# A change to a kernel

A Trainium2 kernel in raw Bass. Each change is traced through the code before it is run; then its result is given, and at the end why.

## The inputs

From the reference program:

~~~python
kernel_name = 'mk_sandwich_d1_jaxref_r8_7156fe'
_drawn_inputs = setup_inputs
def setup_inputs(seed: int=0):
    np.random.seed(seed)
    _w = jnp.asarray
    def _L0_attn_setup():
        import jax, jax.numpy as jnp
        import numpy as np
        N_EMBD = 128
        N_HEAD = 16
        HEAD_SIZE = 64
        LN_EPS = 0.001
        key = jax.random.key(seed)
        ks = jax.random.split(key, 7)
        B, S, D, H, E = (4, 256, N_EMBD, N_HEAD, HEAD_SIZE)
        x = jax.random.normal(ks[0], (B, S, D), dtype=jnp.float32)
        scale = 1.0 / np.sqrt(D)
        Wq = jax.random.normal(ks[1], (H, D, E), dtype=jnp.float32) * scale
        Wk = jax.random.normal(ks[2], (H, D, E), dtype=jnp.float32) * scale
        Wv = jax.random.normal(ks[3], (H, D, E), dtype=jnp.float32) * scale
        Wo = jax.random.normal(ks[4], (H * E, D), dtype=jnp.float32) * scale
        gamma = jnp.ones((D,), dtype=jnp.float32)
        beta = jnp.zeros((D,), dtype=jnp.float32)
        return {'x': x, 'Wq': Wq, 'Wk': Wk, 'Wv': Wv, 'Wo': Wo, 'gamma': gamma, 'beta': beta}
    _L0_attn_in = _L0_attn_setup()
    def _L0_ffn_setup():
        import jax, jax.numpy as jnp
        import numpy as np
        S, B, H, F, E, K = (256, 4, 128, 512, 8, 2)
        key = jax.random.key(seed)
        k1, k2, k3, k4 = jax.random.split(key, 4)
        scale_h = 1.0 / np.sqrt(H)
        scale_f = 1.0 / np.sqrt(F)
        return {'x': jax.random.normal(k1, (S, B, H), dtype=jnp.float32), 'router_w': jax.random.normal(k2, (H, E), dtype=jnp.float32) * scale_h, 'w1': jax.random.normal(k3, (E, H, F), dtype=jnp.float32) * scale_h, 'w2': jax.random.normal(k4, (E, F, H), dtype=jnp.float32) * scale_f}
    _L0_ffn_in = _L0_ffn_setup()
    _d = {'L0_attn_x': _L0_attn_in['x'], 'L0_attn_Wq': _L0_attn_in['Wq'], 'L0_attn_Wk': _L0_attn_in['Wk'], 'L0_attn_Wv': _L0_attn_in['Wv'], 'L0_attn_Wo': _L0_attn_in['Wo'], 'L0_attn_gamma': _L0_attn_in['gamma'], 'L0_attn_beta': _L0_attn_in['beta'], 'L0_ffn_router_w': _L0_ffn_in['router_w'], 'L0_ffn_w1': _L0_ffn_in['w1'], 'L0_ffn_w2': _L0_ffn_in['w2']}
    _x0 = _d['L0_attn_x']
    _d['L0_attn_x'] = jax.random.normal(jax.random.fold_in(jax.random.key(seed), 1), (16, 256, 128), dtype=_x0.dtype)
    del _x0
    return _d
def setup_inputs(seed=0):
    import zlib
    import numpy as np
    out = dict(_drawn_inputs(seed))
    spreads = {'L0_attn_gamma': (1.0, 0.2), 'L0_attn_beta': (0.0, 0.1)}
    factors = {}
    for name, (base, spread) in spreads.items():
        noise = np.random.default_rng([zlib.crc32(name.encode()), seed]).standard_normal(out[name].shape)
        drawn = base * np.exp(spread * noise) if base else spread * noise
        out[name] = jnp.asarray(drawn.astype(out[name].dtype))
    for name, factor in factors.items():
        out[name] = (out[name] * factor).astype(out[name].dtype)
    return out
~~~

## The kernel

This version passes the check below. Parts that the changes do not touch are left out, as marked.

~~~python
from contextlib import ExitStack
import concourse.bass as bass
from concourse import mybir
ALU = mybir.AluOpType
ACT = mybir.ActivationFunctionType
F32 = mybir.dt.float32
F32R = mybir.dt.float32r
BF16 = mybir.dt.bfloat16
U32 = mybir.dt.uint32
I32 = mybir.dt.int32
AX_X = mybir.AxisListType.X
P = 128
# ... lines 13 to 15 left out
def sandwich_kernel(nc, x, wq, wk, wv, wo, gamma, beta, router_w, w1, w2, out):
    B, S, D = x.shape
    H, _, E = wq.shape
    NE, _, F = w1.shape
    T = S // P
    NP = H // 2
# ... lines 22 to 35 left out
    REC = D + 4
    C_ID, C_GATE = D, D + 1
    UNUSED = TILES - K * N // ROWS
    assert (D, E, T, NP, F) == (P, P // 2, 2, 8, 512) and NT % GT == 0
    x_tiles = x.rearrange("b (p t) d -> b p t d", p=P)
    sent = nc.dram_tensor("sent_rows", ((NE + 1) * CAP, REC), F32, kind="Internal").ap()
    back = nc.dram_tensor("expert_rows", (K * N + (NE + UNUSED) * ROWS, D), F32, kind="Internal").ap()
    back_groups = back[0:K * N, :].rearrange("(r g b p t) d -> r g p b t d", r=K, g=NG, p=P, t=T)
    out_groups = out.rearrange("(g b) (p t) d -> g p b t d", g=NG, p=P)
    with ExitStack() as ctx:
# ... lines 46 to 50 left out
        def sem(name):
            if name not in sems:
                sems[name] = ctx.enter_context(nc.semaphore(name))
            return sems[name]
# ... lines 55 to 60 left out
        wo_sb = sb("wo_sb", [P, NP, D])
# ... lines 62 to 64 left out
        w2_sb = sb("w2_sb", [P, NE, NF, D])
        rw_sb = sb("rw_sb", [P, NE])
        gamma_t = sb("gamma_t", [P, T, D])
        beta_t = sb("beta_t", [P, T, D])
# ... lines 69 to 74 left out
        x_in = sb("x_in", [P, T, D])
        x_res = sb("x_res", [P, T, D])
        xn = sb("xn", [P, T, D])
        xn_res = sb("xn_res", [P, T, D])
# ... lines 79 to 89 left out
        hT = sb("hT", [P, 2, S])
        shift = sb("shift", [P, 2, GT])
        x1 = sb("x1", [P, NT, D])
        att = sb("att", [P, T, D])
        z1 = sb("z1", [P, T, D])
        z2 = sb("z2", [P, T, D])
        z3 = sb("z3", [P, T, D])
# ... lines 97 to 100 left out
        xf = sb("xf", [P, T, D])
        rec = [sb(f"rec{r}", [P, T, REC]) for r in range(K)]
        xfT = sb("xfT", [P, S])
# ... lines 104 to 114 left out
        before = sb("before", [P, 2 * T * NE])
# ... lines 116 to 123 left out
        earlier = sb("earlier", [P, P], BF16)
# ... lines 125 to 145 left out
        got = sb("got", [P, RING, 2, REC])
        gT = wv_hi[:].rearrange("p (s i r) -> p s i r", s=2, i=2)
        w1_e = wqk_hi[:].rearrange("p i c -> p (i c)").rearrange("p (s i f) -> p s i f", s=2, i=2)
        hidT = sb("hidT", [P, 2, NF, ROWS])
        yo = v_sb[:].rearrange("p t c -> p (t c)")[:, 0:RING * ROWS].rearrange("p (k t d) -> p k t d", k=RING, t=2)
        zz = w1_in[:].rearrange("p e f -> p (e f)").rearrange("p (s r k d) -> p s r k d", s=4, r=K, k=GT)
        zn = hidT[:, 0].rearrange("p c r -> p (c r)").rearrange("p (s k d) -> p s k d", s=2, k=GT)
        y_out = sb("y_out", [P, 2, GT, D])
        SC = [ctx.enter_context(nc.psum_tensor(f"SC{n}", [P, 2, 512], F32)) for n in range(2)]
        PT0, PT1O, M, A = (bank(n) for n in ("PT0", "PT1O", "M", "A"))
        O = PT1O[:, S:2 * S]
        LATE_Q, EARLY_Q = slice(0, S), slice(S, S + P)
        qk_mm, qk_sb = sem("qk_mm"), sem("qk_sb")
        s_mm = sem("s_mm")
        mx = sem("mx")
        exp_done = sem("exp_done")
        rc, nrm = sem("rc"), sem("nrm")
        t0_mm, t1_mm = sem("t0_mm"), sem("t1_mm")
        pt0_sb, pt1_sb = sem("pt0_sb"), sem("pt1_sb")
        pv_mm, o_sb = sem("pv_mm"), sem("o_sb")
        got_ld = [sem(f"got_ld{k}") for k in range(RING)]
        back_st = [sem(f"back_st{k}") for k in range(RING)]
        zz_ld = [sem(f"zz_ld{k}") for k in range(4)]
        out_st = [sem(f"out_st{k}") for k in range(2)]
        v_mm, v_done = sem("v_mm"), sem("v_done")
        wq_ld = [sem(f"wq_ld{g}") for g in range(2)]
        wk_ld = [sem(f"wk_ld{g}") for g in range(2)]
        w1_in_f, w1_hi_f, w1_lo_f = (w[:].rearrange("p e f -> p (e f)") for w in (w1_in, w1_hi, w1_lo))
        W1_BATCHES = 2
        W1_SLICE = NE * F // (NP * W1_BATCHES)
        block = ctx.enter_context(nc.Block())
        out_bank, rows_bank = A[:, 0:2 * D], PT0[:, 0:ROWS]
# ... lines 178 to 183 stand in the diff
                for b in range(B + LAG):
                    body(b)
            return run
        def half_cols(g):
            return slice(g * H * E // 2, (g + 1) * H * E // 2)
        def there(b, back=0):
            return not isinstance(b, int) or 0 <= b - back < B
        STEPS = NP // 2
        def v_turn(b, u):
            if u == STEPS - 1:
                return (0, 0, 4 * b + 5) if there(b, -1) else None
            return ((1, 0, 4 * b + 2), (0, 1, 4 * b + 3), (1, 1, 4 * b + 4))[u]
        def is_last(b):
            return isinstance(b, int) and b == B - 1
        def at(b, n, size):
            return slice(b * n, b * n + size) if isinstance(b, int) else bass.ds(b * n, size)
        @block.sync
        def _(sp):
            sp.dma_start(x_in[:], x_tiles[0]).then_inc(sem("x_in_ld"), 16)
            def load_qk(g):
                hs = slice(8 * g, 8 * g + 8)
                for i, (src, loaded) in enumerate(((wq, wq_ld[g]), (wk, wk_ld[g]))):
                    sp.dma_start(wqk_in[:, i, half_cols(g)].rearrange("p (h e) -> p h e", h=8),
                                 src[hs].rearrange("h d e -> d h e")).then_inc(loaded, 16)
            load_qk(0)
            sp.dma_start(wv_in[:].rearrange("p (h e) -> p h e", h=H),
                         wv.rearrange("h d e -> d h e")).then_inc(sem("wv_ld"), 16)
            load_qk(1)
            sp.dma_start(wo_sb[:], wo.rearrange("(c p) d -> p c d", p=P)).then_inc(sem("wo_ld"), 16)
            for t in range(T):
                sp.dma_start(gamma_t[:, t, :], gamma.rearrange("(a d) -> a d", a=1).broadcast_to([P, D]))\
                    .then_inc(sem("gb_ld"), 16)
                sp.dma_start(beta_t[:, t, :], beta.rearrange("(a d) -> a d", a=1).broadcast_to([P, D]))\
                    .then_inc(sem("gb_ld"), 16)
            sp.dma_start(rw_sb[:], router_w).then_inc(sem("ffn_ld"), 16)
# ... lines 219 to 291 left out
        def _(pe):
            mm = nc.tensor.matmul
            def x_transpose(b):
                pe.wait_ge(sem("xn_done"), b + 1)
                for t in range(T):
                    last = nc.tensor.transpose(M[:, t * P:(t + 1) * P], xn[:, t, :], ident[:])
# ... lines 298 to 300 left out
            def product3(dst, a_hi, a_lo, b_hi, b_lo, start=True):
                mm(dst, a_hi, b_hi, start=start, stop=False, skip_group_check=True)
                mm(dst, a_hi, b_lo, start=False, stop=False, skip_group_check=True)
                return mm(dst, a_lo, b_hi, start=False, stop=True, skip_group_check=True)
            def qk_proj(c, dst=M):
                cs = slice(c * P, (c + 1) * P)
                for i in range(2):
                    last = product3(dst[:, i * S:(i + 1) * S], wqk_hi[:, i, cs], wqk_lo[:, i, cs],
                                    xt_hi[:], xt_lo[:], start=(i == 0))
                last.then_inc(qk_mm, 1)
            def v_proj(t, half_of_heads):
                cols = slice(half_of_heads * 512, half_of_heads * 512 + 512)
                ts = slice(t * P, (t + 1) * P)
                product3(M[:, :], xt_hi[:, ts], xt_lo[:, ts], wv_hi[:, cols], wv_lo[:, cols]).then_inc(v_mm, 1)
            def scores(par):
                heads = [(k, slice(k * E, (k + 1) * E)) for k in range(2)]
                for k, r in heads:
                    mm(SC[par][:, k, LATE_Q], qk[r, par, 0, P:S], qk[r, par, 1, :], start=True, stop=False,
                       skip_group_check=True)
                for k, r in heads:
                    mm(SC[par][:, k, EARLY_Q], qk[r, par, 0, 0:P], qk[r, par, 1, 0:P], start=False, stop=False,
                       skip_group_check=True)
            def masks(par):
                for k in range(2):
                    last = mm(SC[par][:, k, P:S + P], ident_bf[:], mask[:].rearrange("p n t -> p (n t)"),
                              start=False, stop=True, skip_group_check=True)
                last.then_inc(s_mm, 1)
            def pv(c, par):
                for t, src, cols in ((0, pT0, slice(par * S, (par + 1) * S)),
                                     (1, pT1, slice(par * S + P, (par + 1) * S))):
                    for k in range(2):
                        h = 2 * c + k
                        last = mm(PT1O[k * E:(k + 1) * E, cols], v_sb[:, t, h * E:(h + 1) * E], src[:, par, k, :],
                                  start=(t == 0), stop=(t == 1), skip_group_check=True)
                return last
            def pv_two(c):
# ... lines 337 to 348 stand in the diff
                for k in range(2):
                    last = nc.tensor.transpose(PT1O[:, par * S + k * P:par * S + (k + 1) * P], prob[:, slot, k, 2, :],
                                               ident[:])
                last.then_inc(t1_mm, 1)
                for k in range(2):
                    nc.tensor.transpose(PT0[:, k * S:k * S + P], prob[:, slot, k, 0, :], ident[:])
                    last = nc.tensor.transpose(PT0[:, k * S + P:(k + 1) * S], prob[:, slot, k, 1, :], ident[:])
                last.then_inc(t0_mm, 1)
            def rows_transpose(dst, r):
                pe.wait_ge(sem("xf_done"), r + 1)
# ... lines 359 to 369 stand in the diff
            pe.wait_ge(sem("wqk_lo"), 2)
            qk_proj(0)
            qk_proj(1, PT0)
            pe.wait_ge(sem("mask_ok"), 1)
            pe.wait_ge(qk_sb, 1)
            scores(0)
            pe.wait_ge(qk_sb, 2)
            scores(1)
            masks(0)
            masks(1)
            pe.wait_ge(sem("wv_ok"), 1)
            pe.wait_ge(sem("wo_ld"), 16)
            def step(b, u):
                k = STEPS * b + u
                p = 2 * k
                c = 2 * u
                more = u < STEPS - 1 or there(b, -1)
                if u == 1 and there(b, 2):
                    pe.wait_ge(pt0_sb, p - 2)
                    rows_transpose(PT0, b - 2)
                if more:
                    if k >= 1:
                        pe.wait_ge(v_done, 4 * b + 1 + u)
                    if u == STEPS - 1:
                        pe.wait_ge(sem("xt_split"), b + 2)
                    if k == 1:
                        pe.wait_ge(sem("wqk_lo"), 4)
                    qk_proj((c + 2) % NP)
                if k >= 1:
                    pe.wait_ge(nrm, p - 1)
                    if k >= 2:
                        pe.wait_ge(o_sb, k - 1)
                        pe.wait_ge(pt0_sb, p - 2)
                    if u == 1 and there(b, 2):
                        pe.wait_ge(sem("xfT_sb"), b - 1)
                    p_transpose(p - 2)
# ... lines 406 to 417 stand in the diff
                if k >= 2:
# ... lines 419 to 424 stand in the diff
                if more:
# ... lines 426 to 433 stand in the diff
                if k >= 1:
                    pe.wait_ge(nrm, p)
# ... lines 436 to 441 stand in the diff
                        pe.wait_ge(qk_sb, p + 4)
                    v_proj(turn[0], turn[1])
                if k >= 1:
                    pe.wait_ge(pt0_sb, p)
                    pe.wait_ge(pt1_sb, p)
                    pe.wait_ge(v_done, 4 * b if u == 0 else 4 * b + 2 if u < 3 else 4 * b + 4)
                    pv_two((c - 2) % NP)
                if more:
                    pe.wait_ge(qk_sb, p + 4)
                    pe.wait_ge(exp_done, p + 1)
                    scores(0)
                    pe.wait_ge(exp_done, p + 2)
                    scores(1)
                    masks(0)
                    masks(1)
            def batch(b):
                if not there(b):
                    for j in range(NP):
                        closing(b, j)
                        epilogue_tile(b, j)
                    return
                for u in range(STEPS):
                    step(b, u)
                if is_last(b):
                    end = NP * B
                    pe.wait_ge(nrm, end - 1)
                    pe.wait_ge(pt0_sb, end - 2)
                    pe.wait_ge(o_sb, STEPS * B - 1)
                    p_transpose(end - 2)
                    first_rows()
                    pe.wait_ge(nrm, end)
                    pe.wait_ge(pt0_sb, end - 1)
                    pe.wait_ge(pt1_sb, end - 1)
                    p_transpose(end - 1)
                    pe.wait_ge(exp_done, end)
                    up(0, 0)
            def closing(b, j):
# ... lines 479 to 484 stand in the diff
                    pv_two(NP - 2)
                if b == B and j == 1:
# ... lines 487 to 496 stand in the diff
            def rows_before(r, dst, fresh):
                pe.wait_ge(sem("sel_ok"), r + 1)
                if r:
                    pe.wait_ge(sem("before_sb"), r)
                groups = [(0, [(earlier, 0)]), (1, [(earlier, 1), (ones_bf, 0)]), (2, [(ones_bf, 0), (ones_bf, 1)])]
                for g, terms in groups:
                    for n, (lhs, t) in enumerate(terms):
                        last = mm(dst[:, g * NE:(g + 1) * NE], lhs[:], sel_bf[:, t, :],
                                  start=(fresh and g == 0), stop=(n == len(terms) - 1), skip_group_check=True)
                last.then_inc(sem("before_mm"), 1)
            w2f = w2_sb[:].rearrange("p e c d -> p (e c d)")
            assert F == NF * D
            def experts(first, n):
                return list(nc.values_load_multi_w_load_instructions(
                    expert_of[0:1, at(first, 1, n)], engines=[mybir.EngineType.PE], min_val=0,
                    max_val=(NE - 1) * F,
                    skip_runtime_bounds_check_because="the table's entries are clamped to the last expert")[1])
            def rows_T(n, k, it, dst):
                pe.wait_ge(got_ld[k], 16 * (it + 1))
                if not (isinstance(n, int) and n < 2):
                    pe.wait_ge(sem("g_split"), n)
                for t in range(2):
                    last = nc.tensor.transpose(dst[:, t * P:(t + 1) * P], got[:, k, t, 0:D], ident[:])
                last.then_inc(sem("gT_mm"), 1)
            def up(n, s):
                pe.wait_ge(sem("w1_e"), n + 1)
                pe.wait_ge(sem("g_split"), n + 1)
                if not (isinstance(n, int) and n < 2):
                    pe.wait_ge(sem("gelu"), 2 * n - 2)
                for c in range(NF):
                    fs = slice(c * P, (c + 1) * P)
# ... lines 528 to 532 left out
            def down(n, s, e):
                pe.wait_ge(sem("gelu"), 2 * n + 2)
                if isinstance(n, int) and n == 0:
                    pe.wait_ge(sem("att_done"), B)
# ... lines 537 to 539 left out
                for t in range(2):
                    for c in range(NF):
                        last = mm(out_bank[:, t * D:(t + 1) * D], hidT[:, s, c, t * P:(t + 1) * P],
                                  w2_e[:, c * D:(c + 1) * D], start=(t == 0 and c == 0), stop=(c == NF - 1),
                                  skip_group_check=True)
                last.then_inc(sem("out_mm"), 1)
            def ahead_step(it, k):
# ... lines 547 to 549 left out
                if isinstance(n, int) and n == 0:
                    pe.wait_ge(pt0_sb, NP * B)
# ... lines 552 to 559 left out
            def first_rows():
                pe.wait_ge(sem("w1_ok"), NP * W1_BATCHES)
# ... lines 562 to 564 left out
                rows_T(0, 0, 0, M[:, 0:ROWS])
                rows_T(1, 1, 0, M[:, ROWS:2 * ROWS])
            def epilogue_tile(b, j):
                n = (b - B) * NP // 2 + j // 2
# ... lines 569 to 581 left out
            for g in range(NG):
# ... lines 583 to 585 left out
                for r in range(K):
                    last = mm(sum_bank[g % 4][:], ident[:], zz[:, g % 4, r].rearrange("p t d -> p (t d)"),
# ... lines 588 to 590 left out
        def _(dve):
# ... lines 592 to 600 left out
            def normalise(kind, dst, src, tiles):
                for t in range(tiles):
                    last = v.tensor_scalar(dst[:, t, :], src[:, t, :], mv[kind][:, t, 0:1], rstd[kind][:, t:t + 1],
# ... lines 604 to 616 left out
            def maxima(p):
                par = p % 2
                dve.wait_ge(s_mm, p + 1)
                v.tensor_reduce(nmax[:, par, 1, :], SC[par][:, :, EARLY_Q], AX_X, ALU.max, negate=True)
                v.tensor_reduce(nmax[:, par, 0, :], SC[par][:, :, LATE_Q], AX_X, ALU.max, negate=True).then_inc(mx, 1)
            def normalise_pair(p):
                slot, par = p % 4, p % 2
                dve.wait_ge(exp_done, p + 1)
                v.reciprocal(rden[:, par], den[:, par]).then_inc(rc, 1)
                dve.wait_ge(rc, p + 1)
                v.tensor_tensor(prob[:, slot, :, 1:3, :], prob[:, slot, :, 1:3, :],
                                rden[:, par, 0, :].unsqueeze(2).unsqueeze(3).broadcast_to([P, 2, 2, P]), ALU.mult)
                v.tensor_tensor(prob[:, slot, :, 0, :], prob[:, slot, :, 0, :],
                                rden[:, par, 1, :].unsqueeze(2).broadcast_to([P, 2, P]), ALU.mult).then_inc(nrm, 1)
            def pT1_copy(p):
                par = p % 2
                dve.wait_ge(t1_mm, p + 1)
                v.tensor_copy(pT1[:, par], PT1O[:, par * S:(par + 1) * S].rearrange("p (k s) -> p k s", k=2))\
                    .then_inc(pt1_sb, 1)
            def qk_low(g):
                cs = half_cols(g)
                for i, scale in enumerate((float(E) ** -0.5, 1.0)):
                    dve.wait_ge(sem("wqk_h"), 2 * g + i + 1)
                    v.scalar_tensor_tensor(wqk_lo[:, i, cs], wqk_in[:, i, cs], scale, wqk_hi[:, i, cs].bitcast(F32),
                                           ALU.mult, ALU.subtract).then_inc(sem("wqk_lo"), 1)
            dve.wait_ge(sem("rstd_x"), 1)
            normalise("x", xn, x_in, T).then_inc(sem("xn_done"), 1)
            qk_low(0)
            x_split(0)
            dve.wait_ge(sem("wv_h"), 1)
            v.tensor_tensor(wv_lo[:], wv_in[:], wv_hi[:].bitcast(F32), ALU.subtract).then_inc(sem("wv_ok"), 1)
            def step(b, u):
                p = 2 * (STEPS * b + u)
                first = p == 0
                maxima(p)
# ... lines 652 to 659 stand in the diff
                if first:
                    qk_low(1)
# ... lines 662 to 679 stand in the diff
                if u == 0:
                    if there(b, 2):
                        router(b - 2, 1)
                    if there(b, 3):
                        counts_copy(b - 3, True)
                        dispatch(b - 3)
# ... lines 686 to 693 stand in the diff
                    if there(b, -1):
                        dve.wait_ge(v_mm, 4 * b + 4)
# ... lines 696 to 703 stand in the diff
            def batch(b):
                if there(b):
                    for u in range(STEPS):
                        step(b, u)
                    if is_last(b):
                        normalise_pair(NP * B - 1)
                        pT1_copy(NP * B - 2)
                        first_splits()
                    return
                for j in range(NP):
                    if b == B and j == 0:
                        pT1_copy(NP * B - 1)
                        counts_copy(B - 3, True)
                    if b == B:
                        if j == 1:
                            attended(b - 1)
                            attention_stats(b - 1)
                        if j == 2:
                            first_norm(b - 1)
                        if j == 3:
                            second_stats(b - 1)
                        if j == 5:
                            finish(b - 1)
                            router(B - 1, 0)
                    if not (b == B + 1 and j == 0):
                        router(b - 2, j)
                    if b == B and j == 0:
                        dispatch(B - 3)
                    if j == NP - 1:
                        dispatch(b - 2)
                    if j == 6:
                        counts_copy(b - 2, False)
                    if b == B + 1 and j == NP - 1:
                        late_table(0)
                    n = (b - B) * NP // 2 + j // 2
                    if n == 0 and j == 0:
                        w1_at[:] = experts(2, RING)
                    if j % 2 == 0:
                        tile_step(n, n, w1_at[n])
            def counts_copy(r, attending):
                dve.wait_ge(sem("before_mm"), r + 1)
                v.tensor_copy(before[:, 0:(T + 1) * NE], before_out(attending)).then_inc(sem("before_sb"), 1)
            def over_e(a):
                return a.unsqueeze(2).broadcast_to([P, T, NE])
            def router(r, j):
                if j == 0:
                    rows = x1[:, at(r, T, T), :]
                    dve.wait_ge(sem("x1_done"), r + 1)
                    for t in range(T):
                        v.bn_stats(stat["f"][:, t, :], rows[:, t, :])
                    dve.drain()
                    moments("f", T).then_inc(sem("mv_f"), 1)
                if j == 1:
                    rows = x1[:, at(r, T, T), :]
                    dve.wait_ge(sem("rstd_f"), r + 1)
                    if not (isinstance(r, int) and r == 0):
                        dve.wait_ge(sem("rec_ok"), r)
                    for t in range(T):
                        q = v.tensor_scalar(xf[:, t, :], rows[:, t, :], mv["f"][:, t, 0:1],
# ... lines 763 to 769 stand in the diff
                    v.tensor_tensor(lg[:], logits, over_e(rmax[:]), ALU.subtract).then_inc(sem("lg_done"), 1)
                if j == 4:
                    dve.wait_ge(sem("rexp"), r + 1)
                    v.tensor_reduce(rsum[:], ex[:], AX_X, ALU.add)
                    dve.drain()
                    v.reciprocal(rrs[:], rsum[:])
                    dve.drain()
                    v.tensor_tensor(pr[:], ex[:], over_e(rrs[:]), ALU.mult)
                    dve.drain()
                    for t in range(T):
                        v.max(top[:, t, :], pr[:, t, :])
                    dve.drain()
                    for t in range(T):
                        v.max_index(topi[:, t, :], top[:, t, :], pr[:, t, :])
                if j == 5:
                    dve.drain()
                    v.tensor_copy(topf[:], topi[:])
                    dve.drain()
                    for k in range(K):
                        v.tensor_tensor(sel[k][:], iota_e[:], over_e(topf[:, :, k]), ALU.is_equal)
                    dve.drain()
                    v.tensor_tensor(sel_bf[:], sel[0][:], sel[1][:], ALU.add).then_inc(sem("sel_ok"), 1)
                if j == 6:
                    if not (isinstance(r, int) and r == 0):
                        dve.wait_ge(sem("sent_st"), 16 * K * T * r)
                    for k in range(K):
                        v.tensor_copy(rec[k][:, :, C_GATE], top[:, :, k])
                        v.tensor_copy(rec[k][:, :, C_ID].bitcast(I32), ids[:, k, :])
            def dispatch(r):
                dve.drain()
                v.tensor_scalar(ids[:], ids[:], float(S), None, ALU.add)
                v.tensor_tensor(place[:], before[:, 0:T * NE].rearrange("p (t e) -> p t e", t=T),
                                base[:].unsqueeze(1).broadcast_to([P, T, NE]), ALU.add)
                dve.drain()
                v.tensor_tensor(base[:], base[:], before[:, T * NE:(T + 1) * NE], ALU.add)
                for k in range(K):
                    v.tensor_tensor(picked[:, k], place[:], sel[k][:], ALU.mult)
                dve.drain()
                v.tensor_reduce(slot_f[:], picked[:], AX_X, ALU.add)
                dve.drain()
                v.tensor_copy(slot[:], slot_f[:]).then_inc(sem("slot_ok"), 1)
            def x_stats(b):
                dve.wait_ge(sem("x_in_ld"), 16 * b + 16)
                layer_stats("x", x_in, T, b + 1)
            def x_normalise(b):
                dve.wait_ge(sem("rstd_x"), b + 1)
                dve.wait_ge(sem("xn_kept"), b)
                normalise("x", xn, x_in, T).then_inc(sem("xn_done"), 1)
            def attended(b):
                dve.wait_ge(sem("wo_mm"), b + 1)
                v.tensor_tensor(att[:], xn_res[:], A[:, 0:T * D].rearrange("p (t d) -> p t d", t=T), ALU.add)\
                    .then_inc(sem("att_done"), 1)
            def attention_stats(b):
                dve.wait_ge(sem("att_done"), b + 1)
                layer_stats("a", att, T, b + 1)
            def first_norm(b):
                dve.wait_ge(sem("rstd_a"), b + 1)
                normalise("a", z1, att, T).then_inc(sem("z1_done"), 1)
                if is_last(b):
                    dve.drain()
                    v.tensor_tensor(z2[:], z1[:], gamma_t[:], ALU.mult)
                    dve.drain()
                    v.tensor_tensor(z2[:], z2[:], beta_t[:], ALU.add).then_inc(sem("z2_done"), 1)
            def second_stats(b):
                dve.wait_ge(sem("z2_done"), b + 1)
                layer_stats("z", z2, T, b + 1)
            def finish(b):
                dve.wait_ge(sem("rstd_z"), b + 1)
                normalise("z", z3, z2, T).then_inc(sem("z3_done"), 1)
                if is_last(b):
                    dve.drain()
                    dve.wait_ge(sem("x_res_ld"), 16 * B)
                    v.tensor_tensor(x1[:, at(b, T, T), :], x_res[:], z3[:], ALU.add).then_inc(sem("x1_done"), 1)
            dve.wait_ge(sem("consts_ok"), 1)
            v.tensor_copy(base[:], base0[:])
            def count_tiles(round_up):
                v.tensor_tensor(cnt_f[:], base[0:1, :], base0[0:1, :], ALU.subtract)
                dve.drain()
                v.tensor_scalar(cnt_i[:], cnt_f[:], float(round_up), None, ALU.add)
            def to_float():
                v.tensor_scalar(cnt_i[:], cnt_i[:], ROWS.bit_length() - 1, None, ALU.logical_shift_right)
                dve.drain()
                v.tensor_copy(n_tiles[:], cnt_i[:])
            def spans(n, per_expert):
# ... lines 854 to 935 left out
            def first_splits():
                dve.wait_ge(sem("gT_mm"), 2)
                for n in range(2):
                    split_rows(n, n, M[:, n * ROWS:(n + 1) * ROWS])
# ... lines 940 to 958 left out
            for g in range(NG + 2):
                if g < NG:
                    o = f"o{g % 2}"
                    dve.wait_ge(sem("z_sum"), g + 1)
                    for t in range(GT):
                        v.bn_stats(stat[o][:, t, :], sum_bank[g % 4][:, t * D:(t + 1) * D])
# ... lines 965 to 984 left out
        def _(act):
            a = nc.scalar
            def xt_copy(b):
                act.wait_ge(sem("xt_mm"), b + 1)
                a.activation(xt_st[:].rearrange("d (p t) -> d t p", t=T), M[:, 0:S].rearrange("d (t p) -> d t p", t=T),
                             ACT.Copy).then_inc(sem("xt_st"), 1)
            def qk_copy(p, src=M):
                act.wait_ge(qk_mm, p + 1)
                a.activation(qk[:, p % 2], src[:].rearrange("p (i s) -> p i s", i=2), ACT.Copy).then_inc(qk_sb, 1)
            def exps_early(p, k):
                slot, par = p % 4, p % 2
                act.wait_ge(mx, p + 1)
                return a.activation(prob[:, slot, k, 0, :], SC[par][:, k, EARLY_Q], ACT.Exp,
                                    bias=nmax[:, par, 1, k:k + 1], accum_out=den[:, par, 1, k:k + 1])
            def exps_late(p, k):
                slot, par = p % 4, p % 2
                act.wait_ge(mx, p + 1)
                return a.activation(prob[:, slot, k, 1:3, :].rearrange("p n t -> p (n t)"), SC[par][:, k, LATE_Q],
                                    ACT.Exp, bias=nmax[:, par, 0, k:k + 1], accum_out=den[:, par, 0, k:k + 1])
# ... lines 1004 to 1006 left out
            def v_copy(n, t, half_of_heads):
                act.wait_ge(v_mm, n)
                a.activation(v_sb[:, t, half_of_heads * 512:half_of_heads * 512 + 512], M[:], ACT.Copy)\
                    .then_inc(v_done, 1)
            def o_copy(k):
                act.wait_ge(pv_mm, k)
                a.activation(hT[:].rearrange("c n (t p) -> c n t p", t=T), PT1O[:].rearrange("c (n p t) -> c n t p", n=2, t=T),
                             ACT.Copy).then_inc(o_sb, 1)
            def xfT_copy(src, r):
                act.wait_ge(sem("xfT_mm"), r + 1)
                a.activation(xfT[:], src[:, 0:S], ACT.Copy).then_inc(sem("xfT_sb"), 1)
            def router_exp(r):
                act.wait_ge(sem("lg_done"), r + 1)
                a.activation(ex[:], lg[:], ACT.Exp).then_inc(sem("rexp"), 1)
            def records(r):
                if r:
                    act.wait_ge(sem("sent_st"), 16 * K * T * r)
                for k in range(K):
                    last = a.activation(rec[k][:, :, 0:D], xf[:], ACT.Copy)
                last.then_inc(sem("rec_ok"), 1)
            def qk_high(g):
                cs = half_cols(g)
                for i, (loaded, scale) in enumerate(((wq_ld[g], float(E) ** -0.5), (wk_ld[g], 1.0))):
                    act.wait_ge(loaded, 16)
                    a.activation(wqk_hi[:, i, cs], wqk_in[:, i, cs], ACT.Copy, scale=scale)\
                        .then_inc(sem("wqk_h"), 1)
            qk_high(0)
            xt_copy(0)
            act.wait_ge(sem("wv_ld"), 16)
            a.activation(wv_hi[:], wv_in[:], ACT.Copy).then_inc(sem("wv_h"), 1)
            qk_copy(0)
            qk_copy(1, PT0)
            qk_high(1)
            def step(b, u):
                k = STEPS * b + u
                p = 2 * k
                more = u < STEPS - 1 or there(b, -1)
                if u == 1 and there(b, 2):
                    xfT_copy(PT0, b - 2)
# ... lines 1046 to 1067 stand in the diff
                exps_late(p + 1, 1).then_inc(exp_done, 1)
                turn = v_turn(b, u)
                if turn:
# ... lines 1071 to 1076 stand in the diff
                if there(b):
                    for u in range(STEPS):
                        step(b, u)
                    if is_last(b):
                        pT0_copy(NP * B - 2)
                        pT0_copy(NP * B - 1)
                        gelu(0, 0)
                    return
                for j in range(NP):
                    if j == 2:
                        xfT_copy(M, b - 2)
                    if b == B and j == 0:
                        o_copy(STEPS * B)
                    if j == 3:
                        router_exp(b - 2)
                    if j == 5:
                        records(b - 2)
                    n = (b - B) * NP // 2 + j // 2
                    if j % 2 == 0:
                        gelu(n + 1, (n + 1) % 2)
                    else:
                        gated(n, n, 0)
            def gelu(n, s):
                for u in range(2):
                    act.wait_ge(sem("up_mm"), 2 * n + u + 1)
                    if not (isinstance(n, int) and n < 2):
                        act.wait_ge(sem("out_mm"), n - 1)
                    a.activation(hidT[:, s, 2 * u:2 * u + 2, :].rearrange("p c r -> p (c r)"), SC[s][:, u, :],
                                 ACT.Gelu_apprx_tanh).then_inc(sem("gelu"), 1)
            def gated(n, k, it):
                act.wait_ge(sem("out_mm"), n + 1)
                if not (isinstance(it, int) and it == 0):
                    act.wait_ge(back_st[k], 32 * it)
                for t in range(2):
                    last = a.activation(yo[:, k, t, :], out_bank[:, t * D:(t + 1) * D], ACT.Copy,
# ... lines 1112 to 1135 left out
            for g in range(NG):
# ... lines 1137 to 1140 left out
                for t in range(GT):
                    last_op = a.activation(zn[:, h, t, :], sum_bank[g % 4][:, t * D:(t + 1) * D], ACT.Identity,
# ... lines 1143 to 1145 left out
        def _(pool):
# ... lines 1147 to 1193 left out
                    pool.wait_ge(sem("att_done"), b + 1)
# ... lines 1195 to 1225 left out
            def split_w1(b, first):
# ... lines 1227 to 1230 left out
                for j in range(first, min(first + 3, NP)):
                    n = NP * (b - 1) + j
                    cs = slice(n * W1_SLICE, (n + 1) * W1_SLICE)
                    pool.wait_ge(qk_mm, NP * b + j + 2)
# ... lines 1235 to 1299 left out
~~~

## The check

Each version is built for the chip and then run in the instruction-level simulator with its race detector on. The run must end, and the outputs must be finite and agree with the reference within bounds. A version can fail by a data race, a semaphore race, a deadlock, NaN or inf, wrong values, a read of memory that it has not written, or a refusal by the build. The simulator fills memory that was never written with NaN and refuses most reads of bytes that still belong to an earlier tile. The race detector takes semaphore waits and drains, with what follows from them, as order. Queue order serves between TensorE's matmuls and transposes, except in the row-tile case below; on another engine it does not order a compute instruction's write after an earlier compute instruction's read, whatever the distance. It also counts as data races, when nothing orders them, two engines on one PSUM bank and 32-partition quadrant, reads included; two matmuls from different row tiles of one tiling mode into one bank and quadrant; and two Pool instructions in which different Q7 cores both read or both write the same 16 partitions, the cores being counted from each operand's start partition. A wait on an engine's compute instruction covers its earlier compute instructions. Most reads of SBUF or PSUM bytes last written under another tensor's name are refused, padding included.

## Change 1, to the kernel above

~~~diff
--- before.py
+++ after.py
@@ -178,6 +178,8 @@
         sum_bank = (SC[0][:, 0], SC[0][:, 1], SC[1][:, 0], SC[1][:, 1])
         def before_out(attending):
             return (A[:, T * D:] if attending else O)[:, 0:(T + 1) * NE]
+        def logits_out(attending):
+            return A[:, T * D + (T + 1) * NE:T * D + (2 * T + 1) * NE] if attending else M[:, 0:T * NE]
         LAG = 2
         def over_batches(body):
             def run(eng):
@@ -337,12 +339,11 @@
                 pv(c, 0)
                 pv(c + 1, 1).then_inc(pv_mm, 1)
             def w_o(c):
-                for par in range(2):
-                    for t in range(T):
-                        last = mm(A[:, t * D:(t + 1) * D], hT[:, par, t * P:(t + 1) * P], wo_sb[:, c + par, :],
-                                  start=(c == 0 and par == 0 and t == 0), stop=(c + par == NP - 1),
-                                  skip_group_check=True)
-                if c == NP - 2:
+                par = c % 2
+                for t in range(T):
+                    last = mm(A[:, t * D:(t + 1) * D], hT[:, par, t * P:(t + 1) * P], wo_sb[:, c, :],
+                              start=(c == 0 and t == 0), stop=(c == NP - 1), skip_group_check=True)
+                if c == NP - 1:
                     last.then_inc(sem("wo_mm"), 1)
             def p_transpose(p):
                 slot, par = p % 4, p % 2
@@ -359,11 +360,11 @@
                 for t in range(T):
                     last = nc.tensor.transpose(dst[:, t * P:(t + 1) * P], xf[:, t, :], ident[:])
                 last.then_inc(sem("xfT_mm"), 1)
-            def logits(r):
+            def logits(r, dst, fresh):
                 pe.wait_ge(sem("xfT_sb"), r + 1)
                 for t in range(T):
-                    last = mm(M[:, t * NE:(t + 1) * NE], xfT[:, t * P:(t + 1) * P], rw_sb[:],
-                              start=(t == 0), stop=True, skip_group_check=True)
+                    last = mm(dst[:, t * NE:(t + 1) * NE], xfT[:, t * P:(t + 1) * P], rw_sb[:],
+                              start=(fresh and t == 0), stop=True, skip_group_check=True)
                 last.then_inc(sem("logit_mm"), 1)
             pe.wait_ge(sem("xt_st"), 1)
             pe.wait_ge(sem("xt_split"), 1)
@@ -406,12 +407,6 @@
                 if k == 0:
                     pe.wait_ge(qk_sb, 3)
                     v_proj(0, 0)
-                if u == 0 and there(b, 3):
-                    rows_before(b - 3, before_out(True), False)
-                if u == 1 and there(b, 2):
-                    if more:
-                        pe.wait_ge(qk_sb, p + 3)
-                    logits(b - 2)
                 if u == 2 and there(b, -1):
                     pe.wait_ge(qk_sb, p + 3)
                     x_transpose(b + 1)
@@ -419,6 +414,8 @@
                     pe.wait_ge(o_sb, k - 1)
                     if u == 2 and there(b, 1):
                         pe.wait_ge(sem("att_done"), b)
+                        if there(b, 2):
+                            pe.wait_ge(sem("lg_done"), b - 1)
                     if u == 1 and there(b, 3):
                         pe.wait_ge(sem("before_sb"), b - 2)
                     w_o((c - 4) % NP)
@@ -426,8 +423,6 @@
                     pe.wait_ge(qk_sb, p + 3)
                     if k == 0:
                         pe.wait_ge(v_done, 1)
-                    if u == 1 and there(b, 2):
-                        pe.wait_ge(sem("lg_done"), b - 1)
                     if u == 2 and there(b, -1):
                         pe.wait_ge(sem("xt_st"), b + 2)
                     qk_proj((c + 3) % NP)
@@ -436,6 +431,12 @@
                     pe.wait_ge(pt0_sb, p - 1)
                     pe.wait_ge(pt1_sb, p - 1)
                     p_transpose(p - 1)
+                if k >= 2:
+                    w_o((c - 3) % NP)
+                if u == 0 and there(b, 3):
+                    rows_before(b - 3, before_out(True), False)
+                if u == 1 and there(b, 2):
+                    logits(b - 2, logits_out(True), False)
                 turn = v_turn(b, u)
                 if turn:
                     if more:
@@ -479,6 +480,7 @@
                 if b == B and j == 0:
                     pe.wait_ge(o_sb, STEPS * B - 1)
                     w_o(NP - 4)
+                    w_o(NP - 3)
                     rows_before(B - 3, before_out(True), False)
                     pe.wait_ge(pt0_sb, NP * B)
                     pe.wait_ge(pt1_sb, NP * B)
@@ -487,10 +489,11 @@
                     pe.wait_ge(o_sb, STEPS * B)
                     pe.wait_ge(sem("before_sb"), B - 2)
                     w_o(NP - 2)
+                    w_o(NP - 1)
                 if j == 2:
                     rows_transpose(M, b - 2)
                 if j == 3:
-                    logits(b - 2)
+                    logits(b - 2, logits_out(False), True)
                 if j == 6:
                     pe.wait_ge(o_sb, STEPS * B)
                     rows_before(b - 2, before_out(False), True)
@@ -652,8 +655,6 @@
                 if not first:
                     pT1_copy(p - 2)
                     normalise_pair(p - 1)
-                if u == 1 and there(b, 2):
-                    router(b - 2, 3)
                 maxima(p + 1)
                 if not first:
                     pT1_copy(p - 1)
@@ -662,18 +663,21 @@
                     x_stats(1)
                 if u == 0 and there(b, 2):
                     router(b - 2, 0)
-                if u == 1 and there(b, 1):
-                    attended(b - 1)
+                if u == 1:
+                    if there(b, 1):
+                        attended(b - 1)
+                    if there(b, 2):
+                        router(b - 2, 3)
                 if u == 2:
                     if there(b, 1):
                         first_norm(b - 1)
                     if there(b, 2):
-                        router(b - 2, 5)
+                        router(b - 2, 4)
                 if u == 3:
                     if there(b, 1):
                         finish(b - 1)
                     if there(b, 2):
-                        router(b - 2, 6)
+                        router(b - 2, 5)
                 if is_last(b) and u == STEPS - 1:
                     first_experts()
                 normalise_pair(p)
@@ -686,8 +690,6 @@
                 if u == 1:
                     if there(b, 1):
                         attention_stats(b - 1)
-                    if there(b, 2):
-                        router(b - 2, 4)
                     if there(b, -1):
                         x_normalise(b + 1)
                 if u == 2:
@@ -696,8 +698,11 @@
                         x_split(b + 1)
                     if there(b, 1):
                         second_stats(b - 1)
-                if u == 3 and there(b, -2):
-                    x_stats(b + 2)
+                if u == 3:
+                    if there(b, -2):
+                        x_stats(b + 2)
+                    if there(b, 2):
+                        router(b - 2, 6)
                 if is_last(b) and u in (1, 2):
                     for piece in range(3):
                         early_table(3 * (u - 1) + piece)
@@ -763,7 +768,7 @@
                                             rstd["f"][:, t:t + 1], ALU.subtract, ALU.mult)
                     q.then_inc(sem("xf_done"), 1)
                 if j == 3:
-                    logits = M[:, 0:T * NE].rearrange("p (t e) -> p t e", t=T)
+                    logits = logits_out(there(r + 2)).rearrange("p (t e) -> p t e", t=T)
                     dve.wait_ge(sem("logit_mm"), r + 1)
                     v.tensor_reduce(rmax[:], logits, AX_X, ALU.max)
                     dve.drain()
@@ -1046,22 +1051,20 @@
                 if more:
                     qk_copy(p + 2)
                 exps_early(p, 0)
-                exps_late(p, 0)
                 if k == 0:
                     v_copy(1, 0, 0)
                 if u == 2 and there(b, -1):
                     act.wait_ge(sem("xt_split"), b + 1)
                     xt_copy(b + 1)
+                exps_late(p, 0)
                 if k >= 1:
                     pT0_copy(p - 2)
-                if u == 1 and there(b, 2):
-                    router_exp(b - 2)
-                exps_late(p, 1)
                 if more:
                     qk_copy(p + 3)
-                exps_early(p, 1).then_inc(exp_done, 1)
+                exps_late(p, 1)
                 if k >= 1:
                     pT0_copy(p - 1)
+                exps_early(p, 1).then_inc(exp_done, 1)
                 exps_early(p + 1, 0)
                 exps_late(p + 1, 0)
                 exps_early(p + 1, 1)
@@ -1071,6 +1074,8 @@
                     v_copy(turn[2], turn[0], turn[1])
                 if k >= 1:
                     o_copy(k)
+                if u == 1 and there(b, 2):
+                    router_exp(b - 2)
                 if u == 2 and there(b, 2):
                     records(b - 2)
             def batch(b):
~~~

### Trace

1. Hunks in order.
 - `logits_out`: bank A or M. With T = 2, NE = 8, D = 128, A gives columns 280:296.
 - `w_o(c)`: one head pair per call; `wo_mm` moves to c = 7.
 - `logits(r, dst, fresh)`: destination and start flag become parameters.
 - PE `step`: `rows_before` and `logits` leave their early place; the `qk_sb` wait that served logits goes.
 - PE: `lg_done` wait moves from before `qk_proj((c + 3) % NP)` at u = 1 to before `w_o` at u = 2.
 - PE: after `p_transpose(p - 1)` come the second `w_o`, `rows_before`, and logits into A.
 - `closing`: paired `w_o` calls; logits into M with start.
 - DVE: router 3 follows `attended`; router 4, 5 and 6 each shift later.
 - Router 3 reads `logits_out(there(r + 2))`.
 - ACT: `exps_late`, `exps_early`, `qk_copy`, `pT0_copy` reordered; `router_exp` goes to the end of step u = 1.

2. Columns of bank A. `w_o` uses 0:256, `before_out(True)` uses 256:256+24 = 280, and logits use 280:296. These are disjoint, and within 512. The DVE reads 16 columns, rearranged to [P, 2, 8], which suits `lg` and `rmax`. One PSUM input per instruction holds.

3. Do the written-bits give the right value with `start=False`? The start in A is `w_o(0)` with t = 0, run at u = 2 since (4-4)%8 = 0. It clears the bits of the whole bank. For b = 2: cleared at b = 1, u = 2; the logits land once at b = 2, u = 1, on clear bits, so they overwrite; the next clear is b = 2, u = 2. `rows_before` at u = 0 touches other columns. Each `w_o` column gets pairs 0, 1 (u = 2), 2, 3 (u = 3), 4, 5 (next u = 0), 6, 7 (next u = 1), all between clears. For c = 0, t = 1 also starts on clear bits. Values are right.

4. Pair indices of `w_o`. `par = c % 2` picks hT[:, par]; (c-4)%8 is even and (c-3)%8 is odd, and both halves come from the same `o_copy(k - 1)`. The next `o_copy(k)` waits `pv_mm` k, and `pv_two` follows both `w_o` calls in the PE queue. hT is therefore not overwritten under a reader.

5. Accesses to A around u = 0. PE: `w_o(4)`, `w_o(5)`, then `rows_before(b - 3, ...)`. DVE `counts_copy` waits `before_mm`, the increment on its last matmul. The next PE write to A is `w_o(6)` at u = 1, behind `pe.wait_ge(sem("before_sb"), b - 2)`; the copy for r = b-3 makes exactly that count. This pairing is ordered.

6. Accesses to A around u = 1, for b = 2. PE runs, in order:
 - `w_o(6)`;
 - `qk_proj(5)` and `p_transpose(p - 1)`;
 - `w_o((2 - 3) % 8)` = `w_o(7)`, whose last matmul increments `wo_mm` to 2;
 - `logits(0, logits_out(True), False)`, writing A columns 280:296.
 The DVE in the same step runs `attended(1)`: `dve.wait_ge(sem("wo_mm"), b + 1)`, that is 2, then a `tensor_tensor` reading `A[:, 0:T * D]`. Can that read overlap the logits matmuls?

7. Look for order in either direction. Read before logits would need the PE to wait on `att_done` or a consequence of it. Between `w_o(7)` and the logits matmul the only printed wait is `pe.wait_ge(sem("xfT_sb"), r + 1)` = 1, and the PE already waited for this count before `p_transpose(p - 2)`. It is met by the ACT copy early in the step and says nothing about the DVE. The `att_done` wait stands at u = 2, after the logits.

8. Logits before read would need the DVE to have waited for a PE instruction at or after the logits. Before `attended` it waits `t1_mm` p in `pT1_copy(p - 1)`, whose increment is in `p_transpose(p - 1)`, ahead of `w_o(7)`. The `wo_mm` wait covers `w_o(7)` and earlier instructions only. The `logit_mm` wait comes in `router(b - 2, 3)`, after `attended`. The reverse path is absent too.

9. The columns differ, 0:256 against 280:296, but both operands span all 128 partitions of bank A. The Trainium skill's PSUM page states that a TensorE write and a VectorE read in one bank and quadrant collide even at disjoint columns, and that the guard must be by bank and quadrant. The check counts such an unordered pair. Logits formerly went to M in the main steps, so A had no PE write between `wo_mm` and the `att_done` wait. This happens for every b from 2 to B-1 = 15.

10. Next PE write after router 3. `w_o(0)` at u = 2 waits `att_done` b and `lg_done` b-1. `lg_done` rises on the subtract that reads logits, and the reduce is earlier on the DVE. That later side is closed.

11. Deadlock check at u = 1. DVE `attended` needs `w_o(7)`, which needs `p_transpose(p - 1)`, which waits `nrm` p; `normalise_pair(p - 1)` precedes `attended`. Router 3 needs logits, which need `xfT_sb`, copied at the start of ACT's step. ACT's early `pT0_copy(p - 1)` needs `t0_mm` p; PE gets there with `qk_sb` p+3, already satisfied because `qk_copy(p + 2)` came before, and `exp_done` p from the previous step. `router_exp` waits `lg_done`, and the DVE does not wait for its `rexp` until router 4 in u = 2. No cycle appears.

12. ACT's `exp_done` moves with the last of pair p's four exponentials, still `exps_early(p, 1)`, so `den` is complete at p+1. `qk_copy(p + 3)` waits `qk_mm` p+4, whose projection comes after the previous step's `scores(1)` on the PE queue. The qk slot is free.

13. Router 5 at u = 3 gives `sel_ok` b-1; `rows_before(b - 2)` runs in the next batch at u = 0. `counts_copy` and `dispatch` follow, with `ids` already copied by router 6 at the end of u = 3. This order holds.

14. Tail: for r = B-2 = 14, r+2 = 16 makes `there` false, so DVE reads M; PE writes M in `closing` with `fresh=True`. They agree. At b = B, j = 1, `w_o(7)` is followed by no logits into A, and `down`, the next to write A (`out_bank`), first waits `att_done` B, so `attended(B - 1)` is undisturbed.

15. Weighing: steps 6 to 9 leave two engines unordered on one bank and quadrant in every main batch from b = 2. The values and waits traced elsewhere hold. The forecast is a data race on bank A between `logits` and `attended`, which needs no unlucky schedule for a detector that goes by semaphores.

Verdict before the run: it fails with a data race (chance of passing: 6 in 100).

### Result

The version failed with a data race.

~~~text
PsumBankConflict: PSUM bank conflict (core 0): DVE READ(A) and the earlier PE WRITE(A) both use PSUM bank 7, partitions 0-31, and nothing orders them: the earlier instruction is PE instruction #496 and engine DVE is only synchronized with PE instructions through #494.
Prior Instruction I-1154 :  PE Matmult out=[dt.float32@A_set+288:[[512, 128], [1, 8]]] in=[dt.float32@rw_sb_set:[[8, 128], [1, 8]], dt.float32@xfT_set+128:[[256, 128], [1, 128]]] start_tensor_calc=False stop_tensor_calc=True tile_size=(128, 128) tile_position=(0, 0)  update:S[logit_mm]++1
Current Instruction I-7203 : DVE TensorTensor wait:S[wo_mm]>=2 out=[dt.float32@att_set:[[256, 128], [1, 256]]] in=[dt.float32@xn_res_set:[[256, 128], [1, 256]], dt.float32@A_set:[[512, 128], [1, 256]]] op=AluOpType.add  update:S[att_done]++1
~~~

## Trying a fix

Steps 6 to 9 found it. PE #496 writes `A_set+288`, the t = 1 logits matmul at 280 + 8; the DVE `TensorTensor` waiting `wo_mm>=2` is `attended(1)`, ordered only through #494, the last matmul of `w_o(7)`. PE needs an `att_done` wait before logits, which keeps them in A.

~~~diff
--- before.py
+++ after.py
@@ -437,4 +437,5 @@
                     rows_before(b - 3, before_out(True), False)
                 if u == 1 and there(b, 2):
+                    pe.wait_ge(sem("att_done"), b)
                     logits(b - 2, logits_out(True), False)
                 turn = v_turn(b, u)
~~~

`attended(b - 1)` raises `att_done` to b, so its read of A now precedes both logits matmuls. The new risk is a deadlock, but `attended` needs only `w_o(7)`, `t1_mm` from `p_transpose(p - 1)` and earlier results, all issued before the wait; router 3 comes after it. The next `attended` needs later `w_o` calls, so the count cannot run ahead. Left-out lines and a second race from the reordered queues remain possible. Chance of passing: 88 in 100.

The patched version passed the check.

The pass bears out that holding the logits back behind `att_done` gives the missing order; the patched version was not run on a chip. The patch cures the fault and keeps logits in A. It gives up the overlap of `attended` with the logits and with the `v_proj` and `pv_two` queued behind them. "PE needs an `att_done` wait" is too narrow: the reverse order that step 8 looks for would serve too.

## Why change 1 failed

The rule is that two engines on one PSUM bank and quadrant need an order between them, whatever columns they use. The check states it and the Trainium skill's PSUM page supports it. Before the change the main steps' logits went to M, and the next PE write to A after `wo_mm` stood behind the `att_done` wait at u = 2.

A chip could be harmed too if the two overlap. The PSUM page reports `PSUM_COLLISION`, status 1004 and mostly wrong reads, even for disjoint columns.

The trace in hindsight. Steps 6 to 9 decided it, and they hold: step 8 noted that the `wo_mm` wait "covers `w_o(7)` and earlier instructions only", and step 7 that the `xfT_sb` wait says nothing about the DVE. The failing run settles the missing order at its first occurrence. The patched version's pass supports the closures on the written-bits, on `lg_done` and on deadlock in steps 3, 10 and 11. No deciding step rested on left-out lines.

To carry over. When a matmul result is moved into spare columns of a PSUM bank that another engine reads, check that the reader's semaphore covers the new matmul, or that the matmul waits for the reader: disjoint columns give no protection.
